# A change to a kernel

A Trainium2 kernel in Tile for eight cores. Each change is traced through the code before it is run; then its result is given, and at the end why.

## The inputs

From the reference program:

~~~python
kernel_name = 'mk_conv_preact_d2_conv_nchw256_r2_c597e8'
~~~

The reference program's inputs, by name, type and shape, before any split over the cores:

~~~text
x: bfloat16 [4, 128, 112, 112]
L0_conv_ln_gamma: bfloat16 [128]
L0_conv_ln_beta: bfloat16 [128]
L0_conv_w_qkv: bfloat16 [384, 128]
L0_conv_b_qkv: bfloat16 [384]
L0_conv_w_out: bfloat16 [128, 128]
L0_conv_b_out: bfloat16 [128]
L1_conv_Wqkv: bfloat16 [128, 384]
L1_conv_bqkv: bfloat16 [384]
L1_conv_dw_w: bfloat16 [128, 1, 3, 3]
L1_conv_dw_b: bfloat16 [128]
L1_conv_Wproj: bfloat16 [128, 128]
L1_conv_bproj: bfloat16 [128]
L1_conv_bn1_g: bfloat16 [128]
L1_conv_bn1_b: bfloat16 [128]
L1_conv_bn1_m: bfloat16 [128]
L1_conv_bn1_v: bfloat16 [128]
L1_conv_alpha1: bfloat16 [1]
L1_conv_Wfc1: bfloat16 [128, 1024]
L1_conv_bfc1: bfloat16 [1024]
L1_conv_Wfc2: bfloat16 [1024, 128]
L1_conv_bfc2: bfloat16 [128]
L1_conv_bn2_g: bfloat16 [128]
L1_conv_bn2_b: bfloat16 [128]
L1_conv_bn2_m: bfloat16 [128]
L1_conv_bn2_v: bfloat16 [128]
L1_conv_alpha2: bfloat16 [1]
~~~

## The kernel

This version passes the check below.

~~~python
from concourse import bass, mybir
from concourse.libnrt import PhysicalAddress, get_dma_mask_from_physical, logical_to_physical_core_id
from concourse.kernels.custom_comms.operand import DstId, remote_transfer
from concourse.masks import make_identity
F32 = mybir.dt.float32
BF = mybir.dt.bfloat16
ALU = mybir.AluOpType
AF = mybir.ActivationFunctionType
NT = 6272
WR = 896
def input_shard_spec():
    return {"x": (("core_a", "core_b"), None, "hbm", None)}
def chip_phys(arm):
    lg0 = arm.logical - arm.logical % 8
    return [logical_to_physical_core_id(lg, arm.node_id_4 & 1, trn_type="TRN2") for lg in range(lg0, lg0 + 8)]
def kernel(tc, ins, outs):
    nc = tc.nc
    x, out = ins["x"], outs[0]
    lpc = nc.allow_low_precision(reason="bf16 storage, fp32 accumulation")
    lpc.__enter__()
    V, A, P_, T = nc.vector, nc.scalar, nc.gpsimd, nc.tensor
    def mm(o, l, r, start=True, stop=True, tp=None):
        if tp is None:
            T.matmul(o, l, r, start=start, stop=stop)
        else:
            T.matmul(o, l, r, start=start, stop=stop, tile_position=tp)
    def exchange(dst, src):
        with tc.collective(replica_groups=[list(range(8))], shared_outs=[dst], sems=1) as cc:
            (recv,) = cc.sems
            inc = cc.remote_dma_broadcast_einops(dst, src, remote_sem=recv, repeat="R p f -> S p R f")
            cc.wait_inc(recv, inc, acquire=[dst])
    pid = V.partition_id()
    half = pid % 2
    pbase = (pid // 2) * 2
    itop = nc.s_assert_within(8 + half * (pid - 9), 0, 8)
    ibot = nc.s_assert_within(pid + 1 + half * (7 - pid), 0, 8)
    with tc.sbuf_pool(name="const", bufs=1) as cp:
        rows = cp.tile([32, 128], BF, name="rows")
        x1 = cp.tile([128, NT], BF, name="x1")
        t1 = cp.tile([128, NT], BF, name="t1")
        wq = cp.tile([128, 3, 128], BF, name="wq")
        wo = cp.tile([128, 128], BF, name="wo")
        W1 = cp.tile([128, 384], BF, name="W1")
        Wf1 = cp.tile([128, 1024], BF, name="Wf1")
        Wf2 = cp.tile([128, 8, 128], BF, name="Wf2")
        WP = cp.tile([128, 4, 128], BF, name="WP")
        dwb = cp.tile([128, 32, 9], BF, name="dwb")
        al = cp.tile([128, 2], BF, name="al")
        brow = cp.tile([128, 256], BF, name="brow")
        ident = cp.tile([128, 128], BF, name="ident")
        ones = cp.tile([128, 128], BF, name="ones")
        onesm = cp.tile([128, 1], BF, name="onesm")
        bones = cp.tile([128, 128], F32, name="bones")
        m01 = cp.tile([128, 2], F32, name="m01")
        ind = cp.tile([128, 2], BF, name="ind")
        mask16 = cp.tile([128, 32], F32, name="mask16")
        sm = cp.tile([128, 32], F32, name="sm")
        epsc = cp.tile([128, 1], F32, name="epsc")
        negC = cp.tile([128, 1], F32, name="negC")
        WqT = cp.tile([128, 384], BF, name="WqT")
        Wc = cp.tile([128, 384], BF, name="Wc")
        woT = cp.tile([128, 128], BF, name="woT")
        svec = cp.tile([128, 16], F32, name="svec")
        smb = cp.tile([128, 8], BF, name="smb")
        st1 = cp.tile([128, 2], F32, name="st1")
        e1 = cp.tile([128, 8, 2], F32, name="e1")
        st2 = cp.tile([128, 2], F32, name="st2")
        e2 = cp.tile([128, 8, 2], F32, name="e2")
        bst = cp.tile([128, 14, 6], F32, name="bst")
        bst2 = cp.tile([128, 14, 6], F32, name="bst2")
        vecs = [("L0_conv_ln_gamma", 1), ("L0_conv_ln_beta", 1), ("L0_conv_b_qkv", 3), ("L0_conv_b_out", 1),
                ("L1_conv_bqkv", 3), ("L1_conv_dw_b", 1), ("L1_conv_bproj", 1), ("L1_conv_bn1_g", 1),
                ("L1_conv_bn1_b", 1), ("L1_conv_bn1_m", 1), ("L1_conv_bn1_v", 1), ("L1_conv_bfc1", 8),
                ("L1_conv_bfc2", 1), ("L1_conv_bn2_g", 1), ("L1_conv_bn2_b", 1), ("L1_conv_bn2_m", 1),
                ("L1_conv_bn2_v", 1)]
        col = {}
        off = 0
        V.memset(rows[:], 0.0)
        for n, k in vecs:
            col[n] = off
            off += k
        def C(n, k=0):
            n = ("L0_conv_" if n in ("ln_gamma", "ln_beta", "b_qkv", "b_out") else "L1_conv_") + n
            return sm[:, col[n] + k:col[n] + k + 1]
        with tc.sbuf_pool(name="l0", bufs=1) as lp, tc.psum_pool(name="ps0", bufs=1) as pp:
            xs = lp.tile([128, NT], BF, name="xs")
            xf = x.rearrange("b c h w -> (b c) (h w)")
            A.dma_start(out=wq[:], in_=ins["L0_conv_w_qkv"].rearrange("(j p) c -> p j c", p=128))
            for k in range(7):
                nc.sync.dma_start(out=xs[:, k * WR:(k + 1) * WR], in_=xf[:, k * WR:(k + 1) * WR])
            for i, (n, k) in enumerate(vecs):
                (P_ if i < 6 else nc.sync).dma_start(out=rows[col[n]:col[n] + k, :], in_=ins[n].rearrange("(k p) -> k p", k=k))
            P_.dma_start(out=wo[:], in_=ins["L0_conv_w_out"][:, :])
            nc.sync.dma_start(out=W1[:], in_=ins["L1_conv_Wqkv"][:, :])
            nc.sync.dma_start(out=al[:, 0:1], in_=ins["L1_conv_alpha1"].rearrange("(o a) -> o a", o=1).to_broadcast([128, 1]))
            nc.sync.dma_start(out=al[:, 1:2], in_=ins["L1_conv_alpha2"].rearrange("(o a) -> o a", o=1).to_broadcast([128, 1]))
            nc.sync.dma_start(out=Wf1[:], in_=ins["L1_conv_Wfc1"][:, :])
            nc.sync.dma_start(out=Wf2[:], in_=ins["L1_conv_Wfc2"].rearrange("(m p) o -> p m o", p=128))
            for s in range(4):
                nc.sync.dma_start(out=WP[32 * s:32 * s + 32], in_=ins["L1_conv_Wproj"].rearrange("(i e) o -> e i o", e=32))
                nc.sync.dma_start(out=dwb[32 * s:32 * s + 32].rearrange("p e t -> p (e t)"),
                                  in_=ins["L1_conv_dw_w"][32 * s:32 * s + 32].rearrange("e o a b -> o (e a b)").to_broadcast([32, 288]))
            P_.memset(brow[:], 0.0)
            P_.dma_start(out=brow[0:1, :], in_=ins["L1_conv_bqkv"].rearrange("(o n) -> o n", o=1)[:, 128:384])
            make_identity(nc, ident[:])
            V.memset(ones[:], 1.0)
            V.memset(onesm[:], 1.0 / 128)
            V.memset(epsc[:], 1e-5)
            V.memset(negC[:], 0.0)
            V.memset(ind[:], 0.0)
            V.memset(ind[0:64, 0:1], 1.0)
            V.memset(ind[64:128, 1:2], 1.0)
            idf = lp.tile([128, 128], F32, name="idf")
            V.tensor_copy(idf[:], ident[:])
            b4 = lp.tile([128, 32], F32, name="b4")
            V.reduce_sum(b4[:], idf[:].rearrange("p (g k) -> p g k", k=4), axis=mybir.AxisListType.X)
            V.tensor_scalar(b4[:], b4[:], 0.125, None, op0=ALU.mult)
            V.tensor_copy(bones[:].rearrange("p (g k) -> p g k", k=4), b4[:].rearrange("p (g o) -> p g o", o=1).to_broadcast([128, 32, 4]))
            b16 = lp.tile([128, 8], F32, name="b16")
            V.reduce_sum(b16[:], idf[:].rearrange("p (g k) -> p g k", k=16), axis=mybir.AxisListType.X)
            V.reduce_sum(m01[:], b16[:].rearrange("p (j t) -> p t j", t=2), axis=mybir.AxisListType.X)
            V.tensor_scalar(mask16[:].rearrange("p (t k) -> p t k", t=2), m01[:].rearrange("p (t o) -> p t o", o=1).to_broadcast([128, 2, 16]), 0.25, None, op0=ALU.mult)
            def pa(nm="a"):
                return pp.tile([128, 512], F32, name=nm, tag="a", bufs=4)
            ND = 9
            asum = lp.tile([128, 2, 14 - ND], F32, name="asum")
            junk = lp.tile([128, 448], BF, name="junk")
            for i in range(ND):
                V.bn_stats(bst[:, i, :], xs[:, 448 * i:448 * i + 448])
            ps = pa()
            mm(ps[:, 0:32], rows[0:32, :], ident[0:32, 0:32])
            A.activation(sm[:], ps[:, 0:32], AF.Copy)
            ps = pa()
            for j in range(3):
                mm(ps[:, 128 * j:128 * j + 128], wq[:, j, :], ident[:])
            A.activation(WqT[:], ps[:, 0:384], AF.Copy)
            Wg = lp.tile([128, 384], F32, name="Wg")
            A.activation(Wg[:], ps[:, 0:384], AF.Copy, scale=C("ln_gamma"))
            cent = lp.tile([128, 128], F32, name="cent")
            P_.tensor_scalar(cent[:], idf[:], -1.0 / 128, None, op0=ALU.add)
            ps = pa()
            mm(ps[:, 0:384], cent[:], Wg[:])
            A.activation(Wc[:, 0:128], ps[:, 0:128], AF.Copy, scale=0.25)
            A.activation(Wc[:, 128:256], ps[:, 128:256], AF.Copy)
            WvP = lp.tile([128, 2, 4, 16], BF, name="WvP")
            A.activation(WvP[:].rearrange("c p j d -> c j p d"), ps[:, 256:384].rearrange("c (j p d) -> c j p d", j=4, p=2), AF.Copy)
            P_.tensor_copy(smb[:, 0:1], C("ln_beta"))
            ps = pa()
            mm(ps[:, 0:1], WqT[:, 0:128], smb[:, 0:1])
            mm(ps[:, 1:2], WqT[:, 256:384], smb[:, 0:1])
            mm(ps[:, 128:256], wo[:], ident[:])
            A.activation(woT[:], ps[:, 128:256], AF.Copy)
            bq = svec[:, 0:1]
            V.tensor_scalar(bq, ps[:, 0:1], C("b_qkv", 0), 0.25, op0=ALU.add, op1=ALU.mult)
            V.tensor_scalar(smb[:, 1:2], ps[:, 1:2], C("b_qkv", 2), None, op0=ALU.add)
            ps = pa()
            mm(ps[:, 0:1], woT[:], smb[:, 1:2])
            bo = svec[:, 1:2]
            V.tensor_scalar(bo, ps[:, 0:1], C("b_out"), None, op0=ALU.add)
            def gn_scale(e, s_ap, nb_ap, tag):
                w = lp.tile([128, 8], F32, name="gnw" + tag)
                V.tensor_tensor(w[:, 0:2], e[:, bass.ds(pbase, 1), :].rearrange("p a f -> p (a f)"),
                                e[:, bass.ds(pbase + 1, 1), :].rearrange("p a f -> p (a f)"), op=ALU.add)
                p = pa()
                mm(p[:, 0:2], bones[:], w[:, 0:2])
                V.tensor_copy(w[:, 2:4], p[:, 0:2])
                V.scalar_tensor_tensor(w[:, 4:5], w[:, 2:3], w[:, 2:3], w[:, 3:4], op0=ALU.mult, op1=ALU.subtract)
                V.tensor_scalar(w[:, 4:5], w[:, 4:5], -1.0, 0.0, op0=ALU.mult, op1=ALU.max)
                A.activation(w[:, 5:6], w[:, 4:5], AF.Ln, bias=epsc[:])
                A.activation(s_ap, w[:, 5:6], AF.Exp, scale=-0.5)
                V.scalar_tensor_tensor(nb_ap, w[:, 2:3], -1.0, s_ap, op0=ALU.mult, op1=ALU.mult)
            def stats_out(bs, st, tag):
                mv = lp.tile([128, 2], F32, name="mv" + tag)
                V.bn_aggr(mv[:], bs[:])
                V.tensor_copy(st[:, 0:1], mv[:, 0:1])
                V.scalar_tensor_tensor(st[:, 1:2], mv[:, 0:1], mv[:, 0:1], mv[:, 1:2], op0=ALU.mult, op1=ALU.add)
            for i in range(14 - ND):
                sl = slice(448 * (ND + i), 448 * (ND + i) + 448)
                A.activation(junk[:], xs[:, sl], AF.Identity, accum_out=asum[:, 0, i:i + 1])
                A.activation(junk[:], xs[:, sl], AF.Square, accum_out=asum[:, 1, i:i + 1])
            mv1 = lp.tile([128, 6], F32, name="mv1")
            V.bn_aggr(mv1[:, 0:2], bst[:, 0:ND, :])
            V.scalar_tensor_tensor(mv1[:, 1:2], mv1[:, 0:1], mv1[:, 0:1], mv1[:, 1:2], op0=ALU.mult, op1=ALU.add)
            V.tensor_scalar(mv1[:, 2:4], mv1[:, 0:2], ND / 14.0, None, op0=ALU.mult)
            V.reduce_sum(mv1[:, 4:6], asum[:], axis=mybir.AxisListType.X)
            V.scalar_tensor_tensor(st1[:], mv1[:, 4:6], 1.0 / NT, mv1[:, 2:4], op0=ALU.mult, op1=ALU.add)
            exchange(e1[:], st1[:])
            s1, o1 = svec[:, 2:3], svec[:, 3:4]
            gn_scale(e1, s1, o1, "1")
            NV = 2
            Vb = [lp.tile([128, 14, 4, 32], BF, name=f"Vb{i}") for i in range(NV)]
            for i in range(NV):
                P_.memset(Vb[i][:], 0.0)
            st = [dict() for _ in range(7)]
            GR = [(0, 8), (8, 6)]
            def tl(k, nm, shape, bufs, dt=BF):
                st[k][nm] = lp.tile(shape, dt, name=nm, tag=nm, bufs=bufs)
                return st[k][nm]
            def A1(k):
                g = tl(k, "g", [128, WR], 3)
                sq = tl(k, "sq", [128, WR], 2)
                V.tensor_scalar(g[:], xs[:, k * WR:(k + 1) * WR], s1, o1, op0=ALU.mult, op1=ALU.add)
                (V if k == 0 else P_).tensor_tensor(sq[:], g[:], g[:], op=ALU.mult)
            def A2(k):
                g, sq = st[k]["g"], st[k]["sq"]
                ps = pa()
                for c in range(7):
                    mm(ps[:, c:c + 1], g[:, 128 * c:128 * c + 128], onesm[:])
                for c in range(7):
                    mm(ps[:, 8 + c:9 + c], sq[:, 128 * c:128 * c + 128], onesm[:])
                ln = tl(k, "ln", [128, 3, 8], 2, F32)
                rs = tl(k, "rs", [128, 8], 2)
                V.tensor_copy(ln[:, 0, 0:7], ps[:, 0:7])
                V.tensor_tensor(ln[:, 1, 0:7], ln[:, 0, 0:7], ln[:, 0, 0:7], op=ALU.mult)
                V.tensor_tensor(ln[:, 1, 0:7], ps[:, 8:15], ln[:, 1, 0:7], op=ALU.subtract)
                V.tensor_scalar(ln[:, 1, 0:7], ln[:, 1, 0:7], 0.0, None, op0=ALU.max)
                A.activation(ln[:, 2, 0:7], ln[:, 1, 0:7], AF.Ln, bias=epsc[:])
                A.activation(rs[:, 0:7], ln[:, 2, 0:7], AF.Exp, scale=-0.5)
            def spread(ps, lo, col):
                t = lo
                while t < lo + 448:
                    c = t // 128
                    e = min(lo + 448, 128 * c + 128)
                    mm(ps[:, t - lo:e - lo], col(c), ident[:, t - 128 * c:e - 128 * c])
                    t = e
            def A3(k):
                g, rs = st[k]["g"], st[k]["rs"]
                xn = tl(k, "xn", [128, WR], 2)
                xnv = xn[:].rearrange("p (w r c) -> p r w c", r=8, c=8)
                for hh in range(2):
                    ps = pa()
                    lo = 448 * hh
                    spread(ps, lo, lambda c: rs[:, c:c + 1].to_broadcast([128, 128]))
                    V.tensor_tensor(xnv[:, 4 * hh:4 * hh + 4], g[:, lo:lo + 448].rearrange("p (r w c) -> p r w c", r=4, c=8),
                                    ps[:, 0:448].rearrange("p (r w c) -> p r w c", r=4, c=8), op=ALU.mult)
            def QK(k, hh):
                w0, nw = GR[hh]
                lo, n = 64 * w0, 64 * nw
                xn = st[k]["xn"]
                if hh == 0:
                    tl(k, "Q", [128, WR], 2)
                    tl(k, "Km", [128, 14, 2, 64], 2)
                Q, Km = st[k]["Q"], st[k]["Km"]
                ps = pa()
                mm(ps[:, 0:n], Wc[:, 128:256], xn[:, lo:lo + n])
                ks = lp.tile([128, 512], BF, name="ks", tag="ks", bufs=2)
                A.activation(ks[:, 0:n], ps[:, 0:n], AF.Copy)
                kv = ks[:, 0:n].rearrange("p (w t) -> p w t", t=64)
                P_.tensor_scalar(Km[:, w0:w0 + nw, 0, :], kv, m01[:, 0:1], None, op0=ALU.mult)
                V.tensor_scalar(Km[:, w0:w0 + nw, 1, :], kv, m01[:, 1:2], None, op0=ALU.mult)
                ps = pa()
                mm(ps[:, 0:n], Wc[:, 0:128], xn[:, lo:lo + n])
                A.activation(Q[:, lo:lo + n], ps[:, 0:n], AF.Identity, bias=bq)
            def VV(k, hh):
                w0, nw = GR[hh]
                lo, n = 64 * w0, 64 * nw
                xn = st[k]["xn"]
                vb = Vb[k % NV]
                ps = pa()
                for w in range(nw):
                    for p in range(2):
                        mm(ps[64 * p:64 * p + 64, 64 * w:64 * w + 64], xn[:, lo + 64 * w:lo + 64 * w + 64],
                           WvP[:, p].rearrange("c j d -> c (j d)"), tp=(0, 64 * p))
                vc = lp.tile([128, 512], BF, name="vc", tag="vc", bufs=2)
                V.tensor_copy(vc[:, 0:n], ps[:, 0:n])
                vcv = vc[:, 0:n].rearrange("p (w j d) -> p w j d", j=4, d=16)
                P_.tensor_copy(vb[0:64, w0:w0 + nw, :, 0:16], vcv[0:64])
                P_.tensor_copy(vb[64:128, w0:w0 + nw, :, 16:32], vcv[64:128])
            def SE(k, hh, jj):
                w0, nw = GR[hh]
                n = 64 * nw
                Q, Km = st[k]["Q"], st[k]["Km"]
                if jj == 0:
                    st[k]["P%d" % hh] = lp.tile([128, 4, n], BF, name="P%d" % hh, tag="P%d" % hh, bufs=2)
                Ph = st[k]["P%d" % hh]
                sp = pp.tile([128, 2, 512], F32, name="s", tag="s", bufs=2)
                for w in range(nw):
                    for j2 in range(2):
                        j = 2 * jj + j2
                        mm(sp[:, j2, 64 * w:64 * w + 64], Km[32 * j:32 * j + 32, w0 + w].rearrange("p a t -> p (a t)"),
                           Q[32 * j:32 * j + 32, 64 * (w0 + w):64 * (w0 + w) + 64], tp=(32 * j, 0))
                A.activation(Ph[:, 2 * jj:2 * jj + 2, :], sp[:, :, 0:n], AF.Exp, bias=negC[:])
            def PV(k, hh):
                w0, nw = GR[hh]
                lo, n = 64 * w0, 64 * nw
                Ph, vb = st[k]["P%d" % hh], Vb[k % NV]
                if hh == 0:
                    tl(k, "osb", [128, WR], 2)
                po = pa()
                for w in range(nw):
                    for j in range(4):
                        mm(po[32 * j:32 * j + 32, 64 * w:64 * w + 64], vb[:, w0 + w, j, :], Ph[:, j, 64 * w:64 * w + 64], tp=(0, 32 * j))
                A.activation(st[k]["osb"][:, lo:lo + n], po[:, 0:n], AF.Copy)
            def ZZ(k):
                zp = pa()
                for hh in range(2):
                    w0, nw = GR[hh]
                    Ph = st[k]["P%d" % hh]
                    for pr in range(nw // 2):
                        for j in range(4):
                            c = 8 * (w0 // 2 + pr) + 2 * j
                            mm(zp[:, c:c + 2], Ph[:, j, 128 * pr:128 * pr + 128], ind[:])
                rz = tl(k, "rz", [128, 56], 2)
                V.reciprocal(rz[:], zp[:, 0:56])
                rzx = tl(k, "rzx", [128, 7, 128], 2)
                P_.tensor_copy(rzx[:].rearrange("p a (h d) -> p (a h) d", d=16), rz[:].rearrange("p (h o) -> p h o", o=1).to_broadcast([128, 56, 16]))
            def NO(k):
                rzx, o_sb = st[k]["rzx"], st[k]["osb"]
                on = tl(k, "on", [128, WR], 2)
                for hh in range(2):
                    lo = 448 * hh
                    ps = pa()
                    spread(ps, lo, lambda c: rzx[:, c, :])
                    V.tensor_tensor(on[:, lo:lo + 448], o_sb[:, lo:lo + 448], ps[:, 0:448], op=ALU.mult)
            def PR(k):
                onv = st[k]["on"][:].rearrange("p (w r c) -> p r w c", r=8, c=8)
                for hh in range(2):
                    lo = k * WR + 448 * hh
                    ps = pa()
                    mm(ps[:, 0:448], woT[:], onv[:, 4 * hh:4 * hh + 4])
                    V.scalar_tensor_tensor(x1[:, lo:lo + 448], ps[:, 0:448], bo, xs[:, lo:lo + 448], op0=ALU.add, op1=ALU.add)
                    V.bn_stats(bst2[:, 2 * k + hh, :], x1[:, lo:lo + 448])
            def do(f, k, *a):
                if 0 <= k < 7:
                    f(k, *a)
            for t in range(-3, 8):
                do(SE, t, 0, 0)
                do(SE, t, 0, 1)
                do(PV, t - 1, 1)
                do(ZZ, t - 1)
                do(QK, t + 1, 0)
                do(A2, t + 2)
                do(SE, t, 1, 0)
                do(VV, t + 1, 0)
                do(NO, t - 1)
                do(SE, t, 1, 1)
                do(PV, t, 0)
                do(QK, t + 1, 1)
                do(VV, t + 1, 1)
                do(A3, t + 2)
                do(PR, t - 1)
                do(A1, t + 3)
            stats_out(bst2, st2, "2")
            exchange(e2[:], st2[:])
            s2, o2 = svec[:, 4:5], svec[:, 5:6]
            gn_scale(e2, s2, o2, "2")
        l1ctx = tc.sbuf_pool(name="l1", bufs=1)
        lp = l1ctx.__enter__()
        with tc.psum_pool(name="ps1", bufs=1) as pp:
            W1s = lp.tile([128, 384], BF, name="W1s")
            BR = lp.tile([128, 256], BF, name="BR")
            V.tensor_scalar(W1s[:], W1[:], s2, None, op0=ALU.mult)
            V.scalar_tensor_tensor(BR[:], W1[:, 128:384], o2, brow[:], op0=ALU.mult, op1=ALU.add)
            V.tensor_copy(smb[:, 2:3], o2)
            cs = lp.tile([128, 8], F32, name="cs")
            a1, a2, x1a, x1b, c2 = (svec[:, 6:7], svec[:, 7:8], svec[:, 8:9], svec[:, 9:10], svec[:, 10:11])
            bq1 = svec[:, 11:12]
            wpr = lp.tile([128, 128], BF, name="wpr")
            nc.sync.dma_start(out=wpr[:], in_=ins["L1_conv_Wproj"][:, :])
            alf = lp.tile([128, 2], F32, name="alf")
            V.tensor_copy(alf[:], al[:])
            for n, (bn, a_) in enumerate((("bn1", a1), ("bn2", a2))):
                A.activation(cs[:, 0:1], C(bn + "_v"), AF.Ln, bias=epsc[:])
                A.activation(cs[:, 1:2], cs[:, 0:1], AF.Exp, scale=-0.5)
                V.tensor_tensor(cs[:, 2:3], cs[:, 1:2], C(bn + "_g"), op=ALU.mult)
                V.tensor_tensor(a_, cs[:, 2:3], alf[:, n:n + 1], op=ALU.add)
                V.tensor_tensor(cs[:, 3:4], cs[:, 2:3], C(bn + "_m"), op=ALU.mult)
                V.tensor_tensor(cs[:, 4 + n:5 + n], C(bn + "_b"), cs[:, 3:4], op=ALU.subtract)
            V.scalar_tensor_tensor(c2, C("bfc2"), a2, cs[:, 5:6], op0=ALU.mult, op1=ALU.add)
            V.tensor_copy(smb[:, 3:4], C("dw_b"))
            ps = pp.tile([128, 512], F32, name="k", tag="k", bufs=1)
            mm(ps[:, 0:1], W1[:, 0:128], smb[:, 2:3])
            mm(ps[:, 1:2], wpr[:], smb[:, 3:4])
            V.tensor_tensor(bq1, ps[:, 0:1], C("bqkv", 0), op=ALU.add)
            V.tensor_tensor(cs[:, 6:7], ps[:, 1:2], C("bproj"), op=ALU.add)
            V.tensor_tensor(cs[:, 6:7], cs[:, 6:7], o2, op=ALU.add)
            V.scalar_tensor_tensor(x1b, cs[:, 6:7], a1, cs[:, 4:5], op0=ALU.mult, op1=ALU.add)
            V.tensor_tensor(x1a, a1, s2, op=ALU.mult)
            qp = lp.tile([128, 58, 114], BF, name="qp")
            P_.memset(qp[:, :, 0:1], 0.0)
            P_.memset(qp[:, :, 113:114], 0.0)
            pay = lp.tile([128, 256], BF, name="pay")
            e3 = lp.tile([128, 9, 256], BF, name="e3")
            P_.memset(e3[:, 8, :], 0.0)
            pctx = pp.tile([128, 128], F32, name="ctx", tag="ctx", bufs=1)
            def qproj(t):
                ps = pp.tile([128, 512], F32, name="q", tag="q", bufs=2)
                mm(ps[:, 0:448], W1s[:, 0:128], x1[:, 448 * t:448 * t + 448])
                A.activation(qp[:, 1 + 4 * t:5 + 4 * t, 1:113], ps[:, 0:448].rearrange("p (r c) -> p r c", c=112), AF.Relu, bias=bq1)
            qproj(0)
            qproj(13)
            P_.tensor_copy(pay[:, 32:144], qp[:, 1, 1:113])
            P_.tensor_copy(pay[:, 144:256], qp[:, 56, 1:113])
            for gidx in range(13):
                cks = list(range(4 * gidx, min(49, 4 * gidx + 4)))
                n = len(cks)
                ps = pp.tile([128, 4, 256], F32, name="kv", tag="kv", bufs=2)
                for i, c in enumerate(cks):
                    mm(ps[:, i, :], x1[:, 128 * c:128 * c + 128], W1s[:, 128:384], stop=False)
                    mm(ps[:, i, :], ones[:], BR[:], start=False)
                kk = lp.tile([128, 4, 128], BF, name="kk", tag="kk", bufs=3)
                vv = lp.tile([128, 4, 128], BF, name="vv", tag="vv", bufs=3)
                A.activation(kk[:, 0:n, :], ps[:, 0:n, 0:128], AF.Relu)
                V.tensor_copy(vv[:, 0:n, :], ps[:, 0:n, 128:256])
                for i, c in enumerate(cks):
                    mm(pctx[:], kk[:, i, :], vv[:, i, :], start=(c == 0), stop=(c == 48))
            for i in range(4):
                sl = slice(32 * i, 32 * i + 32)
                V.tensor_tensor(pay[sl, 0:32], pctx[sl, sl], mask16[sl, :], op=ALU.mult)
            exchange(e3[:, 0:8, :], pay[:])
            for t in range(1, 13):
                qproj(t)
            V.tensor_copy(qp[:, 0, 1:113], e3[:, bass.ds(itop, 1), 144:256].rearrange("p a n -> p (a n)"))
            V.tensor_copy(qp[:, 57, 1:113], e3[:, bass.ds(ibot, 1), 32:144].rearrange("p a n -> p (a n)"))
            cx = lp.tile([128, 32], F32, name="cx")
            V.tensor_tensor(cx[:], e3[:, bass.ds(pbase, 1), 0:32].rearrange("p a n -> p (a n)"),
                            e3[:, bass.ds(pbase + 1, 1), 0:32].rearrange("p a n -> p (a n)"), op=ALU.add)
            Wt = lp.tile([128, 9, 32], BF, name="Wt")
            V.tensor_tensor(Wt[:], dwb[:].rearrange("p e t -> p t e"), cx[:].rearrange("p (o e) -> p o e", o=1).to_broadcast([128, 9, 32]), op=ALU.mult)
            xsc = lp.tile([128, NT], BF, name="xsc")
            for k in range(7):
                P_.tensor_scalar(xsc[:, k * WR:(k + 1) * WR], x1[:, k * WR:(k + 1) * WR], x1a, x1b, op0=ALU.mult, op1=ALU.add)
        with tc.psum_pool(name="ps2", bufs=1) as pp:
            for u in range(4):
                ns = 4 if u < 3 else 2
                pc = pp.tile([128, 4, 512], F32, name="pc", tag="pc", bufs=1)
                for tap in range(9):
                    dy, dx = tap // 3, tap % 3
                    for i in range(4):
                        for s in range(ns):
                            r0 = 16 * u + 4 * s + dy
                            mm(pc[32 * s:32 * s + 32, i, 0:448], Wt[32 * i:32 * i + 32, tap, :],
                               qp[32 * i:32 * i + 32, r0:r0 + 4, dx:dx + 112], start=(tap == 0), stop=(tap == 8), tp=(32 * i, 32 * s))
                im = lp.tile([128, 4, 448], BF, name="im", tag="im", bufs=2)
                A.activation(im[0:32 * ns], pc[0:32 * ns, :, 0:448], AF.Copy)
                pr = pp.tile([128, 4, 512], F32, name="pr", tag="pr", bufs=1)
                for i in range(4):
                    for s in range(ns):
                        mm(pr[:, s, 0:448], WP[32 * s:32 * s + 32, i, :], im[32 * s:32 * s + 32, i, :], start=(i == 0), stop=(i == 3), tp=(32 * s, 0))
                sl = slice(1792 * u, 1792 * u + 448 * ns)
                V.scalar_tensor_tensor(t1[:, sl].rearrange("p (s n) -> p s n", s=ns), pr[:, 0:ns, 0:448], a1,
                                       xsc[:, sl].rearrange("p (s n) -> p s n", s=ns), op0=ALU.mult, op1=ALU.add)
        for k in range(7):
            P_.tensor_scalar(x1[:, k * WR:(k + 1) * WR], x1[:, k * WR:(k + 1) * WR], c2, None, op0=ALU.add)
        l1ctx.__exit__(None, None, None)
        ffn_phase(tc, nc, mm, x1, t1, Wf1, Wf2, C, a2, out)
def ffn_phase(tc, nc, mm, x1, t1, Wf1, Wf2, C, a2, out):
    V, A = nc.vector, nc.scalar
    NCH = 7
    CW = NT // NCH
    with tc.sbuf_pool(name="ffn", bufs=1) as fp, tc.psum_pool(name="ps3", bufs=1) as pp:
        ys = [fp.tile([128, CW], BF, name=f"y{k}") for k in range(NCH)]
        rv = [fp.tile([128, 8, CW], BF, name=f"rv{k}") for k in range(NCH)]
        of = out.rearrange("b c (s h) w -> c b s (h w)", s=2)
        with tc.collective(replica_groups=[list(range(8))], shared_outs=[r[:] for r in rv], sems=NCH) as cc:
            for k in range(NCH):
                lo = CW * k
                h = fp.tile([128, 8, CW], BF, name="h", tag="h", bufs=2)
                r = fp.tile([128, CW], BF, name="r", tag="r", bufs=2)
                V.scalar_tensor_tensor(r[:], t1[:, lo:lo + CW], a2, x1[:, lo:lo + CW], op0=ALU.mult, op1=ALU.add)
                for m in range(8):
                    ps = pp.tile([128, 2, 512], F32, name="f1", tag="f1", bufs=3)
                    for s in range(2):
                        mm(ps[:, s, 0:448], Wf1[:, 128 * m:128 * m + 128], t1[:, lo + 448 * s:lo + 448 * s + 448])
                    A.activation(h[:, m, :].rearrange("p (s n) -> p s n", s=2), ps[:, :, 0:448], AF.Gelu, bias=C("bfc1", m))
                for s in range(2):
                    p2 = pp.tile([128, 512], F32, name="f2", tag="f2", bufs=2)
                    for m in range(8):
                        mm(p2[:, 0:448], Wf2[:, m, :], h[:, m, 448 * s:448 * s + 448], start=(m == 0), stop=(m == 7))
                    V.scalar_tensor_tensor(ys[k][:, 448 * s:448 * s + 448], p2[:, 0:448], a2, r[:, 448 * s:448 * s + 448], op0=ALU.mult, op1=ALU.add)
            for arm in tc.SwitchCoreId([mybir.EngineType.Pool, mybir.EngineType.SP], n=128):
                phys_of = chip_phys(arm)
                me = arm.logical % 8
                pa = PhysicalAddress.from_phys(phys_of[0])
                mask = get_dma_mask_from_physical(arm.pa.phys, phys_of[0])
                for k in range(NCH):
                    cc.remote_dma_fused([remote_transfer(dst_ids=[DstId(rid=pa.rid, pnc=pa.pnc)], dma_engine_mask=mask,
                                                         remote_sem=cc.sems[k].sem, src=ys[k][:], dst=rv[k][:, me])])
                if me == 0:
                    tot = sum(bin(get_dma_mask_from_physical(p, phys_of[0])).count("1") for p in phys_of)
                    for k in range(NCH):
                        cc.wait_inc(cc.sems[k], tot, acquire=[rv[k][:]])
                        for b in range(4):
                            nc.sync.dma_start(out=of[:, b, :, k * CW:(k + 1) * CW], in_=rv[k][:, 2 * b:2 * b + 2, :])
~~~

## The check

Each version is built for the chip and then run in the instruction-level simulator with its race detector on. The run must end, and the outputs must be finite and agree with the reference within bounds. A version can fail by a data race, a semaphore race, a deadlock, NaN or inf, wrong values, a read of memory that it has not written, or a refusal by the build. The simulator fills memory that was never written with NaN and refuses most reads of bytes that still belong to an earlier tile. Tile gives a tile its slot at its first write; tiles of one tag take their slots in the order in which the code first writes them, while other ready work may be reordered; a deadlock over slots is found when the kernel is built. The race detector takes semaphore waits and drains, with what follows from them, as order. Queue order serves between TensorE's matmuls and transposes, except in the row-tile case below; on another engine it does not order a compute instruction's write after an earlier compute instruction's read, whatever the distance. It also counts as data races, when nothing orders them, two engines on one PSUM bank and 32-partition quadrant, reads included; two matmuls from different row tiles of one tiling mode into one bank and quadrant; and two Pool instructions in which different Q7 cores both read or both write the same 16 partitions, the cores being counted from each operand's start partition. A wait on an engine's compute instruction covers its earlier compute instructions. Most reads of SBUF or PSUM bytes last written under another tensor's name are refused, padding included.

## Change 1, to the kernel above

~~~diff
--- before.py
+++ after.py
@@ -35,7 +35,9 @@
     itop = nc.s_assert_within(8 + half * (pid - 9), 0, 8)
     ibot = nc.s_assert_within(pid + 1 + half * (7 - pid), 0, 8)
     with tc.sbuf_pool(name="const", bufs=1) as cp:
-        rows = cp.tile([32, 128], BF, name="rows")
+        rows = cp.tile([26, 128], BF, name="rows")
+        rows0 = cp.tile([6, 128], BF, name="rows0")
+        wpr = cp.tile([128, 128], BF, name="wpr")
         x1 = cp.tile([128, NT], BF, name="x1")
         t1 = cp.tile([128, NT], BF, name="t1")
         wq = cp.tile([128, 3, 128], BF, name="wq")
@@ -55,6 +57,7 @@
         ind = cp.tile([128, 2], BF, name="ind")
         mask16 = cp.tile([128, 32], F32, name="mask16")
         sm = cp.tile([128, 32], F32, name="sm")
+        sm0 = cp.tile([128, 6], F32, name="sm0")
         epsc = cp.tile([128, 1], F32, name="epsc")
         negC = cp.tile([128, 1], F32, name="negC")
         WqT = cp.tile([128, 384], BF, name="WqT")
@@ -75,73 +78,99 @@
                 ("L1_conv_bn2_v", 1)]
         col = {}
         off = 0
-        V.memset(rows[:], 0.0)
+        P_.memset(brow[:], 0.0)
         for n, k in vecs:
             col[n] = off
             off += k
         def C(n, k=0):
             n = ("L0_conv_" if n in ("ln_gamma", "ln_beta", "b_qkv", "b_out") else "L1_conv_") + n
-            return sm[:, col[n] + k:col[n] + k + 1]
+            return (sm0 if col[n] < 6 else sm)[:, col[n] + k:col[n] + k + 1]
         with tc.sbuf_pool(name="l0", bufs=1) as lp, tc.psum_pool(name="ps0", bufs=1) as pp:
             xs = lp.tile([128, NT], BF, name="xs")
             xf = x.rearrange("b c h w -> (b c) (h w)")
+            make_identity(nc, ident[:])
             A.dma_start(out=wq[:], in_=ins["L0_conv_w_qkv"].rearrange("(j p) c -> p j c", p=128))
             for k in range(7):
                 nc.sync.dma_start(out=xs[:, k * WR:(k + 1) * WR], in_=xf[:, k * WR:(k + 1) * WR])
             for i, (n, k) in enumerate(vecs):
-                (P_ if i < 6 else nc.sync).dma_start(out=rows[col[n]:col[n] + k, :], in_=ins[n].rearrange("(k p) -> k p", k=k))
-            P_.dma_start(out=wo[:], in_=ins["L0_conv_w_out"][:, :])
+                if i < 4:
+                    A.dma_start(out=rows0[col[n]:col[n] + k, :], in_=ins[n].rearrange("(k p) -> k p", k=k))
+            A.dma_start(out=wo[:], in_=ins["L0_conv_w_out"][:, :])
+            A.preload_act_table_set("natural_log_exp_and_others")
+            for i, (n, k) in enumerate(vecs):
+                if i >= 4:
+                    nc.sync.dma_start(out=rows[col[n] - 6:col[n] - 6 + k, :], in_=ins[n].rearrange("(k p) -> k p", k=k))
             nc.sync.dma_start(out=W1[:], in_=ins["L1_conv_Wqkv"][:, :])
             nc.sync.dma_start(out=al[:, 0:1], in_=ins["L1_conv_alpha1"].rearrange("(o a) -> o a", o=1).to_broadcast([128, 1]))
             nc.sync.dma_start(out=al[:, 1:2], in_=ins["L1_conv_alpha2"].rearrange("(o a) -> o a", o=1).to_broadcast([128, 1]))
+            nc.sync.dma_start(out=brow[0:1, :], in_=ins["L1_conv_bqkv"].rearrange("(o n) -> o n", o=1)[:, 128:384])
+            nc.sync.dma_start(out=wpr[:], in_=ins["L1_conv_Wproj"][:, :])
             nc.sync.dma_start(out=Wf1[:], in_=ins["L1_conv_Wfc1"][:, :])
             nc.sync.dma_start(out=Wf2[:], in_=ins["L1_conv_Wfc2"].rearrange("(m p) o -> p m o", p=128))
             for s in range(4):
                 nc.sync.dma_start(out=WP[32 * s:32 * s + 32], in_=ins["L1_conv_Wproj"].rearrange("(i e) o -> e i o", e=32))
                 nc.sync.dma_start(out=dwb[32 * s:32 * s + 32].rearrange("p e t -> p (e t)"),
                                   in_=ins["L1_conv_dw_w"][32 * s:32 * s + 32].rearrange("e o a b -> o (e a b)").to_broadcast([32, 288]))
-            P_.memset(brow[:], 0.0)
-            P_.dma_start(out=brow[0:1, :], in_=ins["L1_conv_bqkv"].rearrange("(o n) -> o n", o=1)[:, 128:384])
-            make_identity(nc, ident[:])
-            V.memset(ones[:], 1.0)
+            NV = 2
+            Vb = [lp.tile([128, 14, 4, 32], BF, name=f"Vb{i}") for i in range(NV)]
+            idf = lp.tile([128, 128], F32, name="idf")
+            cent = lp.tile([128, 128], F32, name="cent")
+            P_.tensor_copy(idf[:], ident[:])
+            P_.tensor_scalar(cent[:], ident[:], -1.0 / 128, None, op0=ALU.add)
+            for i in range(NV):
+                P_.memset(Vb[i][:], 0.0)
             V.memset(onesm[:], 1.0 / 128)
             V.memset(epsc[:], 1e-5)
             V.memset(negC[:], 0.0)
             V.memset(ind[:], 0.0)
             V.memset(ind[0:64, 0:1], 1.0)
             V.memset(ind[64:128, 1:2], 1.0)
-            idf = lp.tile([128, 128], F32, name="idf")
-            V.tensor_copy(idf[:], ident[:])
-            b4 = lp.tile([128, 32], F32, name="b4")
-            V.reduce_sum(b4[:], idf[:].rearrange("p (g k) -> p g k", k=4), axis=mybir.AxisListType.X)
-            V.tensor_scalar(b4[:], b4[:], 0.125, None, op0=ALU.mult)
-            V.tensor_copy(bones[:].rearrange("p (g k) -> p g k", k=4), b4[:].rearrange("p (g o) -> p g o", o=1).to_broadcast([128, 32, 4]))
-            b16 = lp.tile([128, 8], F32, name="b16")
-            V.reduce_sum(b16[:], idf[:].rearrange("p (g k) -> p g k", k=16), axis=mybir.AxisListType.X)
-            V.reduce_sum(m01[:], b16[:].rearrange("p (j t) -> p t j", t=2), axis=mybir.AxisListType.X)
-            V.tensor_scalar(mask16[:].rearrange("p (t k) -> p t k", t=2), m01[:].rearrange("p (t o) -> p t o", o=1).to_broadcast([128, 2, 16]), 0.25, None, op0=ALU.mult)
+            def masks():
+                V.memset(ones[:], 1.0)
+                b4 = lp.tile([128, 32], F32, name="b4")
+                V.reduce_sum(b4[:], idf[:].rearrange("p (g k) -> p g k", k=4), axis=mybir.AxisListType.X)
+                b16 = lp.tile([128, 8], F32, name="b16")
+                V.reduce_sum(b16[:], idf[:].rearrange("p (g k) -> p g k", k=16), axis=mybir.AxisListType.X)
+                V.tensor_scalar(b4[:], b4[:], 0.125, None, op0=ALU.mult)
+                V.reduce_sum(m01[:], b16[:].rearrange("p (j t) -> p t j", t=2), axis=mybir.AxisListType.X)
+                V.tensor_copy(bones[:].rearrange("p (g k) -> p g k", k=4), b4[:].rearrange("p (g o) -> p g o", o=1).to_broadcast([128, 32, 4]))
+                V.tensor_scalar(mask16[:].rearrange("p (t k) -> p t k", t=2), m01[:].rearrange("p (t o) -> p t o", o=1).to_broadcast([128, 2, 16]), 0.25, None, op0=ALU.mult)
             def pa(nm="a"):
                 return pp.tile([128, 512], F32, name=nm, tag="a", bufs=4)
-            ND = 9
-            asum = lp.tile([128, 2, 14 - ND], F32, name="asum")
-            junk = lp.tile([128, 448], BF, name="junk")
-            for i in range(ND):
-                V.bn_stats(bst[:, i, :], xs[:, 448 * i:448 * i + 448])
+            APC = [1, 3, 5, 8, 11]
+            DPC = [i for i in range(14) if i not in APC]
+            NA, ND = len(APC), len(DPC)
+            asum = lp.tile([128, 2, NA], F32, name="asum")
+            junk = lp.tile([128, 2 * NA, 448], BF, name="junk")
+            for n, i in enumerate(DPC):
+                V.bn_stats(bst[:, n, :], xs[:, 448 * i:448 * i + 448])
+            for n, i in enumerate(APC):
+                sl = slice(448 * i, 448 * i + 448)
+                A.activation(junk[:, 2 * n, :], xs[:, sl], AF.Identity, accum_out=asum[:, 0, n:n + 1])
+                A.activation(junk[:, 2 * n + 1, :], xs[:, sl], AF.Square, accum_out=asum[:, 1, n:n + 1])
+            mv1 = lp.tile([128, 6], F32, name="mv1")
+            V.bn_aggr(mv1[:, 0:2], bst[:, 0:ND, :])
+            V.reduce_sum(mv1[:, 4:6], asum[:], axis=mybir.AxisListType.X)
+            V.scalar_tensor_tensor(mv1[:, 1:2], mv1[:, 0:1], mv1[:, 0:1], mv1[:, 1:2], op0=ALU.mult, op1=ALU.add)
+            V.tensor_scalar(mv1[:, 2:4], mv1[:, 0:2], ND / 14.0, None, op0=ALU.mult)
+            V.scalar_tensor_tensor(st1[:], mv1[:, 4:6], 1.0 / NT, mv1[:, 2:4], op0=ALU.mult, op1=ALU.add)
+            masks()
             ps = pa()
-            mm(ps[:, 0:32], rows[0:32, :], ident[0:32, 0:32])
-            A.activation(sm[:], ps[:, 0:32], AF.Copy)
+            mm(ps[:, 0:6], rows0[:], ident[0:6, 0:6])
+            A.activation(sm0[:], ps[:, 0:6], AF.Copy)
+            psr = pa()
+            mm(psr[:, 0:26], rows[:], ident[0:26, 0:26])
             ps = pa()
             for j in range(3):
                 mm(ps[:, 128 * j:128 * j + 128], wq[:, j, :], ident[:])
             A.activation(WqT[:], ps[:, 0:384], AF.Copy)
             Wg = lp.tile([128, 384], F32, name="Wg")
             A.activation(Wg[:], ps[:, 0:384], AF.Copy, scale=C("ln_gamma"))
-            cent = lp.tile([128, 128], F32, name="cent")
-            P_.tensor_scalar(cent[:], idf[:], -1.0 / 128, None, op0=ALU.add)
             ps = pa()
             mm(ps[:, 0:384], cent[:], Wg[:])
             A.activation(Wc[:, 0:128], ps[:, 0:128], AF.Copy, scale=0.25)
             A.activation(Wc[:, 128:256], ps[:, 128:256], AF.Copy)
+            A.activation(sm[:, 6:32], psr[:, 0:26], AF.Copy)
             WvP = lp.tile([128, 2, 4, 16], BF, name="WvP")
             A.activation(WvP[:].rearrange("c p j d -> c j p d"), ps[:, 256:384].rearrange("c (j p d) -> c j p d", j=4, p=2), AF.Copy)
             P_.tensor_copy(smb[:, 0:1], C("ln_beta"))
@@ -174,23 +203,9 @@
                 V.bn_aggr(mv[:], bs[:])
                 V.tensor_copy(st[:, 0:1], mv[:, 0:1])
                 V.scalar_tensor_tensor(st[:, 1:2], mv[:, 0:1], mv[:, 0:1], mv[:, 1:2], op0=ALU.mult, op1=ALU.add)
-            for i in range(14 - ND):
-                sl = slice(448 * (ND + i), 448 * (ND + i) + 448)
-                A.activation(junk[:], xs[:, sl], AF.Identity, accum_out=asum[:, 0, i:i + 1])
-                A.activation(junk[:], xs[:, sl], AF.Square, accum_out=asum[:, 1, i:i + 1])
-            mv1 = lp.tile([128, 6], F32, name="mv1")
-            V.bn_aggr(mv1[:, 0:2], bst[:, 0:ND, :])
-            V.scalar_tensor_tensor(mv1[:, 1:2], mv1[:, 0:1], mv1[:, 0:1], mv1[:, 1:2], op0=ALU.mult, op1=ALU.add)
-            V.tensor_scalar(mv1[:, 2:4], mv1[:, 0:2], ND / 14.0, None, op0=ALU.mult)
-            V.reduce_sum(mv1[:, 4:6], asum[:], axis=mybir.AxisListType.X)
-            V.scalar_tensor_tensor(st1[:], mv1[:, 4:6], 1.0 / NT, mv1[:, 2:4], op0=ALU.mult, op1=ALU.add)
             exchange(e1[:], st1[:])
             s1, o1 = svec[:, 2:3], svec[:, 3:4]
             gn_scale(e1, s1, o1, "1")
-            NV = 2
-            Vb = [lp.tile([128, 14, 4, 32], BF, name=f"Vb{i}") for i in range(NV)]
-            for i in range(NV):
-                P_.memset(Vb[i][:], 0.0)
             st = [dict() for _ in range(7)]
             GR = [(0, 8), (8, 6)]
             def tl(k, nm, shape, bufs, dt=BF):
@@ -199,8 +214,8 @@
             def A1(k):
                 g = tl(k, "g", [128, WR], 3)
                 sq = tl(k, "sq", [128, WR], 2)
-                V.tensor_scalar(g[:], xs[:, k * WR:(k + 1) * WR], s1, o1, op0=ALU.mult, op1=ALU.add)
-                (V if k == 0 else P_).tensor_tensor(sq[:], g[:], g[:], op=ALU.mult)
+                (V if k < 2 else P_).tensor_scalar(g[:], xs[:, k * WR:(k + 1) * WR], s1, o1, op0=ALU.mult, op1=ALU.add)
+                (V if k < 2 else P_).tensor_tensor(sq[:], g[:], g[:], op=ALU.mult)
             def A2(k):
                 g, sq = st[k]["g"], st[k]["sq"]
                 ps = pa()
@@ -246,7 +261,7 @@
                 ks = lp.tile([128, 512], BF, name="ks", tag="ks", bufs=2)
                 A.activation(ks[:, 0:n], ps[:, 0:n], AF.Copy)
                 kv = ks[:, 0:n].rearrange("p (w t) -> p w t", t=64)
-                P_.tensor_scalar(Km[:, w0:w0 + nw, 0, :], kv, m01[:, 0:1], None, op0=ALU.mult)
+                V.tensor_scalar(Km[:, w0:w0 + nw, 0, :], kv, m01[:, 0:1], None, op0=ALU.mult)
                 V.tensor_scalar(Km[:, w0:w0 + nw, 1, :], kv, m01[:, 1:2], None, op0=ALU.mult)
                 ps = pa()
                 mm(ps[:, 0:n], Wc[:, 0:128], xn[:, lo:lo + n])
@@ -355,8 +370,6 @@
             cs = lp.tile([128, 8], F32, name="cs")
             a1, a2, x1a, x1b, c2 = (svec[:, 6:7], svec[:, 7:8], svec[:, 8:9], svec[:, 9:10], svec[:, 10:11])
             bq1 = svec[:, 11:12]
-            wpr = lp.tile([128, 128], BF, name="wpr")
-            nc.sync.dma_start(out=wpr[:], in_=ins["L1_conv_Wproj"][:, :])
             alf = lp.tile([128, 2], F32, name="alf")
             V.tensor_copy(alf[:], al[:])
             for n, (bn, a_) in enumerate((("bn1", a1), ("bn2", a2))):
~~~

### Trace

1. Diff inventory, in order.
- `rows` shrinks from [32,128] to [26,128]; `rows0` [6,128] and `wpr` [128,128] join the const pool.
- `sm0` [128,6] is added.
- `V.memset(rows[:], 0.0)` is replaced by `P_.memset(brow[:], 0.0)`.
- `C` returns from `sm0` if `col[n] < 6`, else from `sm`.
- `make_identity` moves up; the first vectors and `wo` load on the ACT queue; a table preload is added; the other vectors, `brow` and `wpr` load on SP.
- `Vb`, `idf`, `cent` and their Pool writes move up; `b4`, `b16`, `m01`, `bones`, `mask16` and `ones` move into `masks()`.
- The first statistics use interleaved pieces `APC`/`DPC`; `junk` grows to [128,10,448].
- The row transpose becomes two matmuls, into `ps[:, 0:6]` and `psr[:, 0:26]`, tag "a".
- `A1` takes V for k<2, else Pool for both operations; one `Km` write moves to V; the old `wpr` tile and load are removed.

2. Row counts. The widths in `vecs` are 1, 1, 3, 1 for the first four, which sum to 6. The rest are 3 (`bqkv`), 1, 1, 1, 1, 1, 1, 8 (`bfc1`), 1, 1, 1, 1, 1.
- Running offsets: `bqkv` 6, `dw_b` 9, `bproj` 10, `bn1_g` 11, `bn1_b` 12, `bn1_m` 13, `bn1_v` 14, `bfc1` 15, `bfc2` 23, `bn2_g` 24, `bn2_b` 25, `bn2_m` 26, `bn2_v` 27.
- The end of the list is `off` = 28, not 32. The earlier tile of 32 rows therefore had four rows (28 to 31) that no DMA filled.

3. `rows0` first. The loop `if i < 4: A.dma_start(out=rows0[col[n]:col[n] + k, :], ...)` writes row 0, row 1, rows 2 to 4 and row 5. All six are written before `mm(ps[:, 0:6], rows0[:], ident[0:6, 0:6])` reads them. This part is whole.

4. `rows` next: which partitions are written? The loop is `rows[col[n] - 6:col[n] - 6 + k, :]` for i >= 4.
- First trip: `bqkv`, rows 0 to 2. Middle trip: `bfc1`, rows 9 to 16. Last trip: `bn2_v`, row 21.
- The union is rows 0 to 21, which is 22 rows. The tile has 26, so rows 22 to 25 receive no DMA.
- Does another line fill them? The only earlier cover was `V.memset(rows[:], 0.0)`, and the diff removes it. `P_.memset(brow[:], 0.0)` names a different tile. No other printed line writes `rows`.

5. Who reads rows 22 to 25? `mm(psr[:, 0:26], rows[:], ident[0:26, 0:26])` takes all 26 partitions as the contraction. The Trainium skill's tensor engine page gives a matmul as `lhsT.T @ rhs`, so out[m, n] is the sum over k = 0..25 of rows[k, m] times ident[k, n].
- For k = 22 to 25 the operand is memory that was never written, which the simulator fills with NaN. No earlier pool precedes `const`, so no older tile's finite data is there.
- Can zeros in `ident` hide it? For n = 0, ident[22, 0] is 0, and 0 times NaN is NaN. Thus every one of the 26 columns is poisoned, not only columns 22 to 25, and `A.activation(sm[:, 6:32], psr[:, 0:26], AF.Copy)` carries it to all L1 vectors.
- The read does not depend on schedule: a wait for the DMAs cannot supply rows that no DMA names.

6. Is the poisoned `sm` used? `C("bqkv", 0)`, `C("bn1_v")`, `C("bfc1", m)` and others read it, so `a1`, `a2` and the Gelu bias would be NaN. The damage reaches `out` if the run is not stopped at the read.

7. Remaining places: PSUM tag "a" with 4 buffers. Order of first writes: `ps` (sm0), `psr`, `ps` (wq), `ps` (cent), `ps` (beta). The fifth reuses the first slot, freed by the `sm0` copy. `psr` is released by the copy to `sm[:, 6:32]`, which needs only the `psr` matmul. No cycle of slots arises.

8. Is `sm` columns 0 to 5 read unwritten? `C` sends every `col[n] < 6` to `sm0`; `ln_gamma` 0, `ln_beta` 1, `b_qkv` 2 to 4 and `b_out` 5 all go there. All the L1 names start at 6. Nothing reads `sm[:, 0:6]`.

9. Statistics. `APC` has 5 entries and `DPC` 9, so ND/14 and 1/NT still weigh 9·448 and 5·448 elements. `bst[:, n, :]` fills 0 to 8, and `bst[:, 0:ND, :]` reads those. `junk` pieces 0 to 9 are distinct. Values hold.

10. Moved writes. `brow` is zeroed on Pool, then row 0 is loaded by SP; the tile's overlap makes Tile order them. `cent` is taken from bf16 `ident` with output F32; -1/128 and 127/128 are exact. `ones`, `bones` and `m01` are written in `masks()`, before `gn_scale`, `QK` and the kv matmuls. `wpr` is loaded by SP in full, and the L1 block reads the same tile.

11. Engine legality. Pool's new `tensor_scalar` reads SBUF `xs` and `svec` pointers and writes SBUF `g`; no PSUM is touched. The following Pool multiply reads the same partitions 0 to 127 from the same core split. The `Km` write on V reads SBUF `ks`. The behaviour of `preload_act_table_set` is not printed.

12. Space. `junk` goes from 896 to 8960 bytes in the l0 pool, while `wpr` adds 256 bytes to const. In the later ffn pool, `ys` and `rv` take 7·(1792+14336) = 112896 bytes, `h` 28672 and `r` 3584, about 145 KB beside a const pool near 38 KB. That stays well under 208 KiB.

13. Weighing. One fault is certain on every schedule: the 26-row matmul reads `rows` partitions 22 to 25, which nothing writes once the memset is gone. NaN in `sm` and in the output is its consequence and comes after it. The forecast is a failure by a read of never-written memory, with NaN as the nearest alternative label.

Verdict before the run: it reads memory that it has not written, or goes out of bounds (chance of passing: 3 in 100).

### Result

The version read memory that it had not written, or went out of bounds.

~~~text
concourse.bass_interp.WorkerFailure: Worker process crashed during simulation: 1 (exit code 1), 2 (exit code 1), 3 (exit code 1), 4 (exit code 1), 5 (exit code 1), 6 (exit code 1), 7 (exit code 1), 8 (exit code 1)
Worker 1 raised RuntimeError: Attempt to read data for sbuf tensor rows_145 (id: 6) accessed memory that's partially uninitialized
(The other workers' errors are in this exception's `raised`, and on stderr.)
~~~

## Trying a fix

Steps 4 and 5 found this fault: `rows_145` is the tile `rows`, and its uninitialized part is partitions 22 to 25. The repair must match the tile, contraction and copy to the 22 loaded rows; this keeps the removed memset out, and `sm` columns 28 to 31 have no reader.

~~~diff
--- before.py
+++ after.py
@@ -36,5 +36,5 @@
     ibot = nc.s_assert_within(pid + 1 + half * (7 - pid), 0, 8)
     with tc.sbuf_pool(name="const", bufs=1) as cp:
-        rows = cp.tile([26, 128], BF, name="rows")
+        rows = cp.tile([22, 128], BF, name="rows")
         rows0 = cp.tile([6, 128], BF, name="rows0")
         wpr = cp.tile([128, 128], BF, name="wpr")
@@ -160,5 +160,5 @@
             A.activation(sm0[:], ps[:, 0:6], AF.Copy)
             psr = pa()
-            mm(psr[:, 0:26], rows[:], ident[0:26, 0:26])
+            mm(psr[:, 0:22], rows[:], ident[0:22, 0:22])
             ps = pa()
             for j in range(3):
@@ -171,5 +171,5 @@
             A.activation(Wc[:, 0:128], ps[:, 0:128], AF.Copy, scale=0.25)
             A.activation(Wc[:, 128:256], ps[:, 128:256], AF.Copy)
-            A.activation(sm[:, 6:32], psr[:, 0:26], AF.Copy)
+            A.activation(sm[:, 6:28], psr[:, 0:22], AF.Copy)
             WvP = lp.tile([128, 2, 4, 16], BF, name="WvP")
             A.activation(WvP[:].rearrange("c p j d -> c j p d"), ps[:, 256:384].rearrange("c (j p d) -> c j p d", j=4, p=2), AF.Copy)
~~~

The 19 parameter rows of the old layout after `bqkv` plus its 3 make 22, all loaded before the matmul reads them. The copy fills `sm` columns 6 to 27, and the last name, `bn2_v`, sits at column 27. No space is added. The remaining risk is a second fault hidden behind the first, such as the moved Pool work in `A1` or the table preload; none is visible in the printed lines, so a pass is likely. Chance of passing: 88 in 100.

The patched version passed the check.

The pass confirms that 22 rows suffice for the tile, the contraction and the copy, and that no second fault stood behind the first in this check; it says nothing of a chip, where the patched version was not run. The patch cures the fault: nothing unwritten is read any more. It adds no order and gives up no part of the change. The three edits were run only together. They are not the only repair, although the try says that the repair must take this form: a memset of all 26 rows of `rows` before the loads would also leave nothing unwritten. That was not run, and it would bring back the memset that the change removed.

## Why change 1 failed

The deciding rule is the stated check: most reads of memory that the version has not written are refused, this matmul's read of `rows` among them, and no schedule supplies rows that no load names. Before the change the 32-row tile had the same kind of slack, rows 28 to 31, but `V.memset(rows[:], 0.0)` covered it.

On a chip (not run) the stale rows meet zeros of `ident` for columns 0 to 21, and columns 22 to 25 feed nothing that `C` reads. Finite leftovers would therefore do no harm; NaN or infinity bits could poison every column. What those SBUF bytes would hold is not known here, so harm is unclear.

The trace in hindsight. The forecast was right. Step 4 decided it, and its count recounts correctly; step 5 takes it to the matmul that reads the tile. The result settles step 13's ranking: the read is refused before any NaN reaches `sm` or `out`. Step 12 summed the ffn pool and left the l0 pool, where `junk` grows, without a total; the patched version keeps that `junk` and passes. Step 11 left `preload_act_table_set` open as unprinted; the patched version keeps that line too. Step 1 lists `idf` among Pool writes that move up, without saying that its copy also changes engine, from `V.tensor_copy` to `P_.tensor_copy`; the fault does not turn on it.

To carry over. When a change splits or shrinks a staging tile and drops its memset, add up the rows that the loads really write and compare the sum with the partitions the next whole-tile read takes.
